# A change to a kernel

A Trainium2 kernel in Tile. Each change is traced through the code before it is run; then its result is given, and at the end why.

## The inputs

From the reference program:

~~~python
kernel_name = 'mk_gps_d1_gnn_r16_1fc262'
~~~

The reference program's inputs, by name, type and shape:

~~~text
x: float32 [3125, 256]
src: int32 [100000]
dst: int32 [100000]
L0_gnn_theta_w: float32 [256, 256]
L0_gnn_theta_b: float32 [256]
L0_gnn_phi_w: float32 [256, 256]
L0_gnn_phi_b: float32 [256]
L0_mix_w_qkv: float32 [1536, 256]
L0_mix_w_out: float32 [256, 512]
L0_mix_b_out: float32 [256]
L0_ffn_Wr: float32 [256, 8]
L0_ffn_br: float32 [8]
L0_ffn_ln_g: float32 [8, 256]
L0_ffn_ln_b: float32 [8, 256]
L0_ffn_W1: float32 [8, 256, 1024]
L0_ffn_b1: float32 [8, 1024]
L0_ffn_W2: float32 [8, 1024, 256]
L0_ffn_b2: float32 [8, 256]
~~~

## The kernel

This version passes the check below. Parts that the changes do not touch are left out, as marked.

~~~python
from contextlib import ExitStack
import concourse.bass as bass
import concourse.tile as tile
from concourse import mybir
from concourse._compat import with_exitstack
from concourse.masks import make_identity
F32 = mybir.dt.float32
BF16 = mybir.dt.bfloat16
I32 = mybir.dt.int32
I16 = mybir.dt.int16
U32 = mybir.dt.uint32
AF = mybir.ActivationFunctionType
OP = mybir.AluOpType
AX = mybir.AxisListType
PSUM = bass.MemoryType.PSUM
DRAM = bass.MemoryType.DRAM
P = 128
N = 3125
NT = 25
NP = NT * P
TAIL = N - (NT - 1) * P
D = 256
NE = 100000
T = 782
EP = P * T
HEADS, DH = 8, 64
INNER = HEADS * DH
E = 8
H = 1024
FC = H // P
DENSE = (5, 6, 7, 0, 1, 2, 3, 4)
SM = 4 + FC
EPS = 1e-5
NEG = -1.0e38
GROUPS = ((12, 25), (5, 12), (1, 5), (0, 1))
STEPS = (240, 195, 194, 126)
CAPS = (512, 256, 176)
LOT = (256, 256, 176)
G = len(GROUPS)
# ... lines 40 to 45 stand in the diff
LAG, STORED, PER_MIX = 6, 4, 6
PER_TILE = (5, 7, 4)
TICK = 1.25
ROWS = 256
KEYS = 391
KR = EP // KEYS
DUMP = NP
MAGIC = 1597463007.0
@with_exitstack
def gps_layer(ctx: ExitStack, tc: tile.TileContext, x, src, dst, thetaT, phiT, gbias, wq, wkvT,
              woT, bout, wr, br, small, w12, b2, out):
    nc = tc.nc
    keep = ctx.enter_context(tc.tile_pool(name="keep", bufs=1))
    dram = ctx.enter_context(tc.tile_pool(name="dram", bufs=1, space=DRAM))
    clock = {"now": 0.0, "edges": 0, "tasks": 0, "pe": 0.0}
    def on_pe(us):
        clock["pe"] = max(clock["pe"], clock["now"]) + us / TICK
    def row_index(ap):
        return bass.IndirectOffsetOnAxis(ap=ap, axis=0)
    issued = []
    ahead = []
    def behind(now):
        for a in now:
# ... lines 69 to 74 left out
    def move(queue, to, of):
        now = queue.dma_start(to, of)
        if moved:
            tc.add_manual_dep(now.ins, moved[-1].ins.name, mybir.DependencyInfo(
                mybir.DependencyClass.NoSync, mybir.DependencyReason.DATA), reason="issue order")
        moved[:] = [now]
    def gather(to, table, index):
        got = nc.gpsimd.indirect_dma_start(out=to, out_offset=None, in_=table, in_offset=row_index(index))
# ... lines 83 to 95 left out
    ident = keep.tile([P, P], F32, name="ident")
    make_identity(nc, ident)
    win = ExitStack()
    wide = win.enter_context(tc.tile_pool(name="win", bufs=WN))
    mm = win.enter_context(tc.tile_pool(name="mm", bufs=2, space=PSUM))
    early = ExitStack()
    ea = early.enter_context(tc.tile_pool(name="early", bufs=1))
    apart = keep.tile([P, P], F32, name="apart")
    nc.gpsimd.iota(apart, pattern=[[1, P]], base=0, channel_multiplier=-1, allow_small_or_imprecise_dtypes=True)
    before = keep.tile([P, P], F32, name="before")
    nc.vector.tensor_scalar(before, apart, 0.0, None, op0=OP.is_gt)
# ... lines 107 to 112 left out
    following = to_next(ea, apart)
    one_less = ea.tile([P, P], F32, name="one_less")
    nc.vector.tensor_scalar(one_less, apart, 1.0, None, op0=OP.is_equal)
    wraps_b = ea.tile([P, P], F32, name="wraps_b")
    nc.vector.tensor_scalar(wraps_b, apart, float(1 - P), None, op0=OP.is_equal)
    ones = keep.tile([P, P], F32, name="ones")
    nc.vector.memset(ones, 1.0)
    count = keep.tile([P, E], F32, name="count")
    nc.gpsimd.iota(count, pattern=[[1, E]], base=0, channel_multiplier=0, allow_small_or_imprecise_dtypes=True)
    one_h = keep.tile([P, 1], BF16, name="one_h")
    nc.vector.memset(one_h, 1.0)
    node = keep.tile([P, NT], F32, name="node")
    nc.gpsimd.iota(node, pattern=[[P, NT]], base=0, channel_multiplier=1, allow_small_or_imprecise_dtypes=True)
    lane = node[:, 0:1]
    eps = keep.tile([P, 1], F32, name="eps")
    nc.vector.memset(eps, EPS)
    real = keep.tile([P, 1], F32, name="real")
    nc.vector.tensor_scalar(real, lane, float(TAIL), None, op0=OP.is_lt)
    dstI = ea.tile([P, T], I32, name="dstI")
    srcI = keep.tile([P, T], I32, name="srcI")
    cut = keep.tile([P, T], F32, name="cut")
    x_sb = keep.tile([P, NT, D], F32, name="x_sb")
    SPLIT = GROUPS[0][0]
    xn_lo = keep.tile([P, SPLIT, D], F32, name="xn_lo")
    xn_hi = keep.tile([P, NT - SPLIT, D], F32, name="xn_hi")
    def xn2(i):
        return xn_lo[:, i, :] if i < SPLIT else xn_hi[:, i - SPLIT, :]
    def xnT(i, c=None):
        rows = xn2(i).rearrange("p (c k) -> p c k", c=2)
        return rows if c is None else rows[:, c, :]
    end_i = keep.tile([P, NT], I32, name="end_i")
# ... lines 144 to 150 stand in the diff
    sm = keep.tile([P, SM, E], F32, name="sm")
    table = keep.tile([P, 1], F32, name="table")
    no_edge = keep.tile([P, FIRST, NT], F32, name="no_edge")
    bad = keep.tile([P, 2 * G - 1], F32, name="bad")
    share = keep.tile([P, 2, NT], F32, name="share")
    slot_i = keep.tile([P, 2, NT], I32, name="slot_i")
    from_i = keep.tile([P, 2, NT], I32, name="from_i")
    full = keep.tile([P, E], F32, name="full")
    nc.vector.memset(bad, 0.0)
    def rows_of(of, g):
        n = STEPS[g] if g < G else REST
        return of[P * COL[g]:P * (COL[g] + n)].rearrange("(p t) -> p t", t=n)
    x_rows = x[0:(NT - 1) * P].rearrange("(i p) d -> p i d", p=P)
    def load_x():
        nc.vector.memset(x_sb[:, NT - 1, :], 0.0)
        for i0 in range(0, NT - 1, 6):
            move(nc.sync, x_sb[:, i0:i0 + 6, :], x_rows[:, i0:i0 + 6, :])
        move(nc.sync, x_sb[0:TAIL, NT - 1, :], x[(NT - 1) * P:N])
    def moments(pool, of, n):
        st = pool.tile([P, nc.vector.BN_STATS_DIM], F32, name=f"st{n}")
        nc.vector.bn_stats(st, of)
        mv = pool.tile([P, nc.vector.BN_AGGR_DIM], F32, name=f"mv{n}")
        nc.vector.bn_aggr(mv, st)
# ... lines 174 to 203 stand in the diff
            for stage, ago in stages:
                if 0 <= k - ago < len(pieces):
                    next(pieces[k - ago], None)
    def search(pool, work, ps, flat):
        table = flat.rearrange("(r t) -> r t", t=KEYS)
        ends = work.tile([P, 2], I32, name="ends")
        with nc.allow_non_contiguous_dma(reason="one edge of each run"):
            for k in range(2):
                move(nc.sync, ends[:, k:k + 1], table[k * P:(k + 1) * P, KEYS - 1:KEYS])
        ends_f = work.tile([P, 2], F32, name="ends_f")
        nc.vector.tensor_copy(ends_f, ends)
        row = work.tile([P, NP], I16, name="row")
        nc.gpsimd.iota(row, pattern=[[1, NP]], base=0, channel_multiplier=0)
        past_p = ps.tile([P, NT, 2], F32, name="past_p")
        for k in range(2):
            past = work.tile([P, NP], BF16, name="past")
            nc.vector.tensor_scalar(past, row, ends_f[:, k:k + 1], None, op0=OP.is_le)
            for i in range(NT):
                nc.tensor.matmul(past_p[:, i, k:k + 1], past[:, i * P:(i + 1) * P], one_h, start=True, stop=True)
        run = pool.tile([P, NT], F32, name="run")
        nc.vector.tensor_reduce(run, past_p, AX.X, OP.add)
        keys = {}
        def fetch():
# ... lines 227 to 232 left out
    def places(pool, ps, run, keys, bound, following):
# ... lines 234 to 248 left out
        for (i0, i1), most in bound:
            nc.vector.scalar_tensor_tensor(end_i[:, i0:i1], has[:, i0:i1], float(most), has[:, i0:i1], op0=OP.is_le,
                                           op1=OP.mult)
    def borders(pool, ps, firsts, lasts, ok, following):
# ... lines 253 to 263 left out
        to = pool.tile([P, n], F32, name="to")
        nc.vector.tensor_tensor(to, fl[:, 1, 0:n], next_p, OP.not_equal)
        nc.vector.tensor_scalar(to, to, ok, None, op0=OP.mult)
        valid = pool.tile([P, n], F32, name="valid")
        nc.vector.tensor_scalar(valid, fl[:, 1, 0:n], 0.0, None, op0=OP.is_ge)
        nc.vector.tensor_tensor(to, to, valid, OP.mult)
        dump = pool.tile([P, 1], F32, name="dump")
        nc.vector.tensor_scalar(dump, lane, float(DUMP), None, op0=OP.add)
        nc.vector.tensor_scalar(valid, fl[:, 1, 0:n], dump, None, op0=OP.subtract)
        nc.vector.tensor_tensor(to, to, valid, OP.mult)
        nc.vector.tensor_scalar(to, to, dump, None, op0=OP.add)
        nc.vector.tensor_tensor(to_node[:, 0:n, :], to[:, :, None].to_broadcast([P, n, NT]),
                                node[:, None, :].to_broadcast([P, n, NT]), OP.subtract)
        new = pool.tile([P, P], F32, name="new")
        rows = pool.tile([P, 2, P], F32, name="rows")
        for g in range(n):
            rows_p = ps.tile([P, 2, P], F32, name="mm")
            for k in range(2):
                nc.tensor.transpose(rows_p[:, k, :], fl[:, k, g:g + 1].to_broadcast([P, P]), ident)
# ... lines 283 to 296 left out
    def fold(g, j, t, last):
        if last is not None:
            nc.vector.scalar_tensor_tensor(g[:, j, :], last, cut[:, t:t + 1], g[:, j, :], op0=OP.add, op1=OP.max)
        return g[:, j, :]
    def carry(pool, ps, g, last, chain, carried):
        lt_p = ps.tile([P, 2, P], F32, name="mm")
        for c in range(2):
            nc.tensor.transpose(lt_p[:, c, :], last[:, c * P:(c + 1) * P], ident)
        on_pe(0.7)
        yield 3 if g < G - 1 else 1
        st = pool.tile([P, 2, P], F32, name="ct", bufs=2)
        for c in range(2):
            nc.vector.tensor_tensor_scan(st[:, c, :], through[:, g, :], lt_p[:, c, :],
                                         chain[0][:, c, P - 1:P] if chain else 0.0, op0=OP.add, op1=OP.max)
        chain[:] = [st]
        yield 2 if g < G - 1 else 1
        cr_p = ps.tile([P, D], F32, name="mm")
        for c in range(2):
            nc.tensor.transpose(cr_p[:, c * P:(c + 1) * P], st[:, c, :], ident)
        on_pe(0.7)
        yield 3 if g < G - 1 else 1
        cr = pool.tile([P, D + 1], F32, name=f"cr{g}", bufs=1)
        nc.vector.memset(cr[:, D:D + 1], 1.0)
        nc.vector.tensor_copy(cr[:, 0:D], cr_p)
        carried[g] = cr
    def last_rows(work, i, table):
# ... lines 323 to 338 stand in the diff
        nc.vector.tensor_scalar(v, v, -0.5, None, op0=OP.mult)
        for _ in range(3):
            t = work.tile([P, 2], F32, name="root_t")
            nc.vector.tensor_mul(t, y, y)
            nc.vector.tensor_mul(t, t, v)
            nc.vector.scalar_tensor_tensor(y, t, 1.5, y, op0=OP.add, op1=OP.mult)
        return y
    def token_tile(work, ps, i, r1, slices, carried, top, top_i, newton=False, then=None,
                   also=None, at_once=None):
        xi = x_sb[:, i, :]
        def after(ticks):
            return min(ticks, at_once) if at_once else ticks
        picks = []
        for g in slices:
            picks.append(work.tile([P, P], F32, name="oh", bufs=G))
            nc.vector.tensor_scalar(picks[-1], apart, to_node[:, g, i:i + 1], None, op0=OP.is_equal)
        yield after(3)
        if also is not None:
            while "rows" not in also:
                yield 0.5
            nc.vector.tensor_max(r1, r1, also["rows"])
            nc.vector.tensor_max(r1[0:FIRST, :], r1[0:FIRST, :], also["first"])
        r2 = ps.tile([P, D + 1], F32, name="am")
# ... lines 362 to 367 left out
        none = work.tile([P, 1], F32, name="none")
        nc.vector.tensor_scalar(none, r2[:, D:D + 1], -1.0, -NEG, op0=OP.add, op1=OP.mult)
        nc.vector.scalar_tensor_tensor(r1, r2[:, 0:D], none, r1, op0=OP.add, op1=OP.max)
        nc.vector.tensor_add(r1, r1, xn2(i))
# ... lines 372 to 374 left out
        mean, var = moments(work, xi, 1)
        rs = work.tile([P, 2], F32, name="rs1")
        nc.vector.tensor_scalar(rs[:, 0:1], var, EPS, None, op0=OP.add)
        nc.vector.reciprocal(rs[:, 1:2], rs[:, 0:1])
        nc.vector.tensor_scalar(rs[:, 1:2], rs[:, 1:2], var, EPS, op0=OP.mult, op1=OP.add)
        if newton:
            rs = roots(work, rs)
            yield 1
        else:
            nc.scalar.activation(rs, rs, AF.Sqrt)
            yield after(4)
            nc.vector.reciprocal(rs, rs)
        off = work.tile([P, 1], F32, name="off")
        nc.vector.scalar_tensor_tensor(off, mean, -1.0, rs[:, 0:1], op0=OP.mult, op1=OP.mult)
        xt = work.tile([P, D], F32, name="xt")
        nc.scalar.activation(xt, xi, AF.Identity, bias=off, scale=rs[:, 0:1])
        if then:
            both = work.tile([P, 1], F32, name="both")
            nc.vector.tensor_mul(both, rs[:, 0:1], rs[:, 1:2])
            normalize(xn2(i), xi, mean, both)
            then()
        else:
            nc.scalar.activation(xn2(i), xt, AF.Copy, scale=rs[:, 1:2])
        yield after(3)
        tr = ps.tile([P, 2, P], F32, name="mm")
        for c in range(2):
            nc.tensor.transpose(tr[:, c, :], xt[:, c * P:(c + 1) * P], ident)
        on_pe(0.6)
        yield after(3)
        xtT = work.tile([P, 2, P], F32, name="xtT", bufs=1)
        nc.scalar.copy(xtT, tr)
        yield after(2)
        lg = ps.tile([P, E], F32, name="mm")
        nc.tensor.matmul(lg, ones[0:1, :], br_sb, start=True, stop=False)
# ... lines 409 to 414 left out
    def shares(ro, i0, i1, top, top_i, made, wait=0):
        nt = i1 - i0
        s0, s1 = share[:, 0, i0:i1], share[:, 1, i0:i1]
        nc.vector.tensor_sub(s1, top[:, :, 0], top[:, :, 1])
        if not wait:
            nc.scalar.activation(s1, s1, AF.Tanh, scale=0.5)
# ... lines 421 to 423 left out
        for k in range(2):
            nc.vector.tensor_tensor(pick[:, k], which[:, :, k:k + 1].to_broadcast([P, nt, E]),
                                    count[:, None, :].to_broadcast([P, nt, E]), OP.is_equal)
        made.append(pick)
        if wait:
            yield wait
            nc.scalar.activation(s1, s1, AF.Tanh, scale=0.5)
# ... lines 431 to 433 left out
    def slots(ro, ps, g, half, i0, i1, pick, taken):
        first, cap = GROUPS[g][0], CAPS[g]
        of_group = (GROUPS[g][1] - first) * P
        nt = i1 - i0
        took = ro.tile([P, nt, E], F32, name="took")
        nc.vector.tensor_add(took, pick[:, 0], pick[:, 1])
        if i1 == NT:
# ... lines 441 to 443 left out
        nc.tensor.matmul(cnt_p[:, 1], ones, took, start=True, stop=True)
# ... lines 445 to 467 left out
        nc.vector.tensor_reduce(bad[:, 1 + 2 * g + half:2 + 2 * g + half], lost.rearrange("p i e -> p (i e)"), AX.X, OP.add)
# ... lines 469 to 471 left out
        nc.vector.tensor_tensor(rank, rank, base[:, None, :].to_broadcast([P, nt, E]), OP.add)
        dump = ro.tile([P, nt], F32, name="dump2")
        nc.vector.tensor_scalar(dump, node[:, i0:i1], float(E * cap - first * P), None, op0=OP.add)
        away = ro.tile([P, nt, E], F32, name="away")
        nc.vector.tensor_tensor(away, dump[:, :, None].to_broadcast([P, nt, E]), rank, OP.subtract)
# ... lines 477 to 480 left out
        nc.vector.tensor_tensor(mine, pick, rank[:, None, :, :].to_broadcast([P, 2, nt, E]), OP.mult)
        slot_f = ro.tile([P, 2, nt], F32, name="slot_f")
        nc.vector.tensor_reduce(slot_f, mine, AX.X, OP.add)
        nc.vector.tensor_scalar(from_i[:, :, i0:i1], slot_f, float(E * cap), None, op0=OP.min)
# ... lines 485 to 487 left out
        nc.vector.tensor_copy(slot_i[:, :, i0:i1], slot_f)
    def rows_in(i):
        return P if i < NT - 1 else TAIL
    HALF = FC * D
# ... lines 492 to 495 left out
    def load_w(pool, e, queue, parts=None):
        w = pool.tile([P, 2 * HALF], F32, name="w")
        if parts is None:
            move(queue, w, w12[e])
        else:
            for k in range(0, 2 * HALF, HALF // 2):
                part = slice(k, k + HALF // 2)
                parts.append(lambda part=part: move(queue, w[:, part], w12[e, :, part]))
        return first_of(w[:, 0:HALF]), second_of(w[:, HALF:2 * HALF])
    class Units:
        def __init__(self, ps, act, whole=False):
            self.ps, self.act, self.behind, self.whole = ps, act, None, whole
        def run(self, e, w1t, xe, w2t, done, between, parts, part):
            n = parts * part
            hT = []
            for f in range(FC):
# ... lines 512 to 515 left out
                nc.scalar.activation(hT[f][:, 0:n], hp[:, 0:n], AF.Gelu, bias=sm[:, 4 + f, e:e + 1])
# ... lines 517 to 523 left out
        def second(self, f):
            if self.behind is None:
# ... lines 526 to 544 left out
    class Stream:
        def __init__(self, wts, act, ps):
            self.wts, self.act, self.ps = wts, act, ps
            self.lots, self.through, self.open = [], set(), True
            self.held = {}
# ... lines 550 to 558 left out
        def at(self, to):
            return xn_hi[:, 4 * to:4 * to + 4, :]
# ... lines 561 to 563 left out
        def rows(self, v):
            if 2 * v < len(self.lots) and ("xs", v) not in self.held:
                xs = self.held["xs", v] = self.at(v % 2)
                to, of = self.as_two(xs, v), self.two(xs_d, v)
                if self.lots[2 * v][0] == G - 2 and self.lots[2 * v][1] == 0:
                    for k in range(2):
                        move(nc.scalar, to[:, k], of[:, k])
                else:
                    move(nc.scalar, to, of)
        def turn(self, u):
            if ("xs", u // 2) in self.held and ("tr", u) not in self.held:
                tr = self.held["tr", u] = self.ps.tile([P, 2, ROWS], F32, name="trf", bufs=1)
                n = self.half(u)
                for c in range(2):
                    for r in range(2):
                        nc.tensor.transpose(tr[:, c, r * n:(r + 1) * n],
                                            self.held["xs", u // 2][0:n, u % 2 * 2 + r, c * P:(c + 1) * P],
                                            ident[0:n, 0:n])
                on_pe(1.2)
        def scaled(self, u):
            if ("tr", u) in self.held and ("xe", u) not in self.held:
                e = self.lots[u][1]
                xe = self.held["xe", u] = self.act.tile([P, 2, ROWS], F32, name="xe")
                for c in range(2):
                    n = 2 * self.half(u)
                    nc.scalar.activation(xe[:, c, 0:n], self.held["tr", u][:, c, 0:n], AF.Identity,
                                         bias=sm[:, 2 + c, e:e + 1], scale=sm[:, c, e:e + 1])
        def next_w(self, q, parts=None):
            if q < (G - 1) * E:
                self.held["w", q] = load_w(self.wts, q % E, nc.scalar, parts)
# ... lines 594 to 596 left out
        def go(self):
# ... lines 598 to 602 left out
            while True:
                if u == len(self.lots):
# ... lines 605 to 609 left out
                    if G - 3 in self.through:
                        nc.scalar.activation(table, eps, AF.Sqrt)
                    while u == len(self.lots):
                        yield 1
                if ("xe", u) not in self.held:
# ... lines 615 to 625 left out
                def done(r, yp, u=u, ys=ys):
                    g, e, h = self.lots[u]
                    n = self.half(u)
                    nc.tensor.matmul(yp[0:n, :], ident[0:E, e:e + 1].to_broadcast([E, n]), b2_sb, start=False, stop=True)
                    nc.scalar.copy(ys[0:n, u % 2 * 2 + r, :], yp[0:n, :])
                    if u % 2 and r:
                        move(nc.scalar, self.two(ys_d, u // 2), self.as_two(ys, u // 2))
# ... lines 633 to 644 left out
                w1t, w2t = self.held["w", q]
                if u + 1 == len(self.lots) and not self.open:
                    clock["last lot"] = True
                for _ in units.run(e, w1t, self.held["xe", u], w2t, done, between, 2, self.half(u)):
                    yield room()
                u += 1
            for k in range(3):
                dense_w[DENSE[k]] = self.held["w", q - 2 + k]
# ... lines 653 to 658 left out
    def dense_tile(act, ps, mm, i, shared, w, next_w, order=range(E), ready=None):
        tr = mm.tile([P, 2, P], F32, name="mm")
        for c in range(2):
            nc.tensor.transpose(tr[:, c, :], xn2(i)[:, c * P:(c + 1) * P], ident)
        xT = act.tile([P, 2, P], F32, name="xT", bufs=1)
        nc.vector.tensor_copy(xT, tr)
        held = {}
        def scaled(k):
            if k < E:
                e = order[k]
                held["xe", e] = act.tile([P, 2, ROWS], F32, name="xe")
                for c in range(2):
                    nc.vector.tensor_scalar(held["xe", e][:, c, 0:P], xT[:, c, :], sm[:, c, e:e + 1],
                                            sm[:, 2 + c, e:e + 1], op0=OP.mult, op1=OP.add)
        if ready is not None:
# ... lines 674 to 677 left out
        while ready is not None and "through" not in ready:
            yield 1
        o = act.tile([P, D], F32, name="o", bufs=1)
        def second_bias():
            bt_p = mm.tile([E, P], F32, name="mm")
            nc.tensor.transpose(bt_p, full, ident)
            bt = act.tile([E, P], F32, name="bt", bufs=1)
            nc.vector.tensor_copy(bt, bt_p)
            held["bt"] = bt
        def add_bias():
            bb = mm.tile([P, D], F32, name="mm")
            nc.tensor.matmul(bb, held["bt"], b2_sb, start=True, stop=True)
            nc.vector.tensor_add(x_sb[:, i, :], x_sb[:, i, :], bb)
        units = Units(ps, act, True)
        for k, e in enumerate(order):
# ... lines 693 to 699 left out
                between.update({3: second_bias, 5: add_bias})
            if k > 1:
                between[1] = lambda k=k: (next_w(k - 2), scaled(k + 1))
            while k == 1 and not shared:
                yield 1
            for _ in units.run(e, w[e][0], held["xe", e], w[e][1], done, between, 1, P):
                yield 1
        nc.vector.tensor_add(o, o, x_sb[:, i, :])
        for _ in units.last():
            yield 1
        n = rows_in(i)
        move(nc.sync, out[i * P:i * P + n, :], o[0:n])
    def all_of(steps):
        for _ in steps:
            pass
    ET = mybir.EngineType
    by_hand = ExitStack()
    by_hand.enter_context(tc.manual_schedule(engines={ET.PE, ET.DVE, ET.Activation, ET.SP}))
    first = ExitStack()
    work = first.enter_context(tc.tile_pool(name="first", bufs=3))
    once = first.enter_context(tc.tile_pool(name="once", bufs=1))
    ps1 = first.enter_context(tc.tile_pool(name="first_p", bufs=2, space=PSUM))
    ps0 = first.enter_context(tc.tile_pool(name="past_p", bufs=1, space=PSUM))
# ... lines 723 to 739 stand in the diff
    move(nc.scalar, wkv, wkvT.rearrange("(c p) e -> p c e", p=P))
    mixp = early.enter_context(tc.tile_pool(name="mix", bufs=2))
    p1 = early.enter_context(tc.tile_pool(name="p1", bufs=1, space=PSUM))
# ... lines 743 to 754 stand in the diff
        move(nc.scalar, sm, small)
        low = ea.tile([1, D], F32, name="low")
        nc.vector.memset(low, NEG)
# ... lines 758 to 768 stand in the diff
        for g, cap in enumerate(CAPS):
            move(nc.scalar, ys_d[g][E * cap:E * cap + 1, :], zero[0:1, 0, :])
            n = LOT[g] // 2
            fill = xs_d[g][0:E * cap].rearrange("(e p t) d -> e p t d", p=n, e=E)
            for e in range(E):
                yield 6
                move(nc.scalar, fill[e], zero[0:n].to_broadcast([n, cap // n, D]))
    def order():
        for g in range(1, G):
            cuts(dstI, COL[g], COL[g + 1])
            yield 1
        n = G + 1
        fl = ea.tile([P, 2, n + 1], F32, name="fl")
        for g in range(n):
            end = COL[g + 1] if g < G else T
            nc.vector.tensor_copy(fl[:, 0, g:g + 1], dstI[:, COL[g]:COL[g] + 1])
            nc.vector.tensor_copy(fl[:, 1, g + 1:g + 2], dstI[:, end - 1:end])
        nc.vector.memset(fl[:, 1, 0:1], float(N))
        yield 1
        prev_p = mm.tile([P, n], F32, name="mm")
        nc.tensor.matmul(prev_p, one_less, fl[:, 1, 1:n + 1], start=True, stop=False)
        nc.tensor.matmul(prev_p, wraps_b, fl[:, 1, 0:n], start=False, stop=True)
        rises = ea.tile([P, T - 1], BF16, name="rises")
        nc.vector.tensor_tensor(rises, dstI[:, 1:T], dstI[:, 0:T - 1], OP.is_gt)
        yield 1
        nc.vector.tensor_reduce(bad[:, 0:1], rises, AX.X, OP.add)
        yield 1
        flag = ea.tile([P, 2 * n], F32, name="flag")
# ... lines 797 to 801 left out
        rise = ea.tile([P, 1], F32, name="rise")
        nc.vector.tensor_reduce(rise, flag, AX.X, OP.add)
# ... lines 804 to 806 left out
        nc.tensor.matmul(all_p, ones, bad[:, 0:1], start=True, stop=True)
# ... lines 808 to 812 left out
        yield from borders(ea, mm, firsts, lasts, ok, following)
# ... lines 814 to 816 left out
        yield from places(ea, mm, run, keys, [(GROUPS[g], P * COL[g + 1]) for g in range(G)], following)
    def first_nodes():
        part = ea.tile([P, REST], I32, name="part")
        nc.vector.tensor_scalar(part, srcI[:, COL[G]:T], P - 1, None, op0=OP.bitwise_and)
        low = ea.tile([P, REST], F32, name="of_lane")
        nc.vector.tensor_scalar(low, part, lane, None, op0=OP.subtract)
        part = ea.tile([P, REST], I32, name="part")
        nc.vector.tensor_scalar(part, srcI[:, COL[G]:T], 7, None, op0=OP.logical_shift_right)
        high = ea.tile([P, REST], F32, name="of_tile")
        nc.vector.scalar_tensor_tensor(high, dstI[:, COL[G]:T], float(NT), part, op0=OP.mult, op1=OP.add)
        nc.vector.tensor_scalar(high, high, lane, None, op0=OP.subtract)
        yield 1
        counts = no_edge.rearrange("p k i -> p (k i)")
        some = 7
        for t0 in range(0, REST, some):
            n = min(some, REST - t0)
            ones_of = []
            for name, at, width in (("lanes", low, P), ("tiles", high, FIRST * NT)):
                ones_of.append(ea.tile([P, some, width], BF16, name=name))
                nc.vector.tensor_tensor(ones_of[-1][:, 0:n, :], apart[:, None, 0:width].to_broadcast([P, n, width]),
                                        at[:, t0:t0 + n, None].to_broadcast([P, n, width]), OP.is_equal)
                yield 2
            count_p = mm.tile([P, FIRST * NT], F32, name="mm")
            for t in range(n):
                nc.tensor.matmul(count_p, ones_of[0][:, t, :], ones_of[1][:, t, :], start=(t == 0), stop=(t == n - 1))
            yield 3
            if t0 == 0:
                nc.vector.tensor_copy(counts, count_p)
            else:
                nc.vector.tensor_tensor(counts, counts, count_p, OP.add)
        nc.vector.tensor_scalar(counts, counts, 0.5, NEG, op0=OP.is_lt, op1=OP.mult)
    dots_p = p1.tile([P, 4, P], F32, name="dots_p")
    def mixer_weights():
        wm = ea.tile([P, 2 * 2 * HEADS], F32, name="wm")
        wkv_h = wkv.rearrange("p c (h e) -> p (c h) e", e=DH)
# ... lines 852 to 857 stand in the diff
            for c in range(2):
                nc.tensor.matmul(kv[:, k, :], xnT(i, c), wkv[:, c, k * INNER:(k + 1) * INNER],
# ... lines 860 to 868 stand in the diff
        yield 2
        rs = mixp.tile([P, 2 * HEADS], F32, name="rsk")
        nc.scalar.activation(rs, var, AF.Sqrt, bias=eps, scale=1.0 / DH)
# ... lines 872 to 878 stand in the diff
        yield 3
        knf = kn.rearrange("p h e -> p (h e)")
        for r in range(4):
            nc.tensor.matmul(dots_p[:, r, :], vn[:, r * P:(r + 1) * P], knf[:, r * P:(r + 1) * P],
                             start=(i == 0 and r == 0), stop=(i == NT - 1), skip_group_check=True)
    def mixer_product():
        yield 6
        dt = ea.tile([P, 4, P], F32, name="dt")
        nc.vector.memset(dt, 0.0)
        for s in range(2):
            half = slice(s * DH, (s + 1) * DH)
            nc.vector.tensor_scalar(dt[half, :, half], dots_p[half, :, half], 1.0 / N, None, op0=OP.mult)
        yield 1
        gs = ea.tile([P, 4, D], F32, name="gs")
        for r in range(4):
            gp = mm.tile([P, D], F32, name="mm")
            nc.tensor.matmul(gp, dt[:, r, :], wo_sb[:, r, :], start=True, stop=True)
            yield 2
            nc.scalar.copy(gs[:, r, :], gp)
        for c in range(2):
            mp = mm.tile([P, D], F32, name="mm")
            for r in range(4):
                nc.tensor.matmul(mp, wq_sb[:, r, c * P:(c + 1) * P], gs[:, r, :], start=(r == 0), stop=(r == 3))
            yield 3
            nc.scalar.copy(am_w[:, c, D:2 * D], mp)
    tasks = []
    def start(task, at=None):
        clock["tasks"] += 1
        tasks.append([clock["now"] if at is None else at, clock["tasks"], task])
    def tick():
        while True:
# ... lines 910 to 914 left out
            wait = next(one[2], None)
            if wait is None:
# ... lines 917 to 931 left out
    class Both:
        def tile(self, shape, dt, name):
            return (at_hand["amp"] if name == "am" else mm).tile(shape, dt, name=name)
# ... lines 935 to 940 left out
    def dispatch(g, half, i0, i1, top, top_i, taken):
        ro = at_hand["route"]
        while not all(i in routed for i in range(i0, i1)) or len(taken) < half:
# ... lines 944 to 946 left out
        at = i0 - GROUPS[g][0]
        rest = shares(ro, i0, i1, top[:, at:at + i1 - i0, :], top_i[:, at:at + i1 - i0, :], made,
                      15 if g == G - 2 and half == 0 else 0)
        start(rest, clock["now"] + next(rest))
        yield from slots(ro, mm, g, half, i0, i1, made[0], taken)
        yield 1 if g == G - 2 else 14
        put = []
        for i in range(i0, i1):
            n = rows_in(i)
            for k in range(2):
                put.append((xs_d[g][:], slot_i[0:n, k, i:i + 1], xn2(i)[0:n]))
        scatter(*put)
    def group(g):
        i0, i1 = GROUPS[g]
        ro = at_hand["route"]
        top = ro.tile([P, i1 - i0, E], F32, name="top")
        top_i = ro.tile([P, i1 - i0, E], U32, name="top_i")
# ... lines 964 to 984 left out
        half = (i0 + i1 + 1) // 2
        waiting = [dispatch(g, 0, i0, half, top, top_i, taken), dispatch(g, 1, half, i1, top, top_i, taken)]
        for one in waiting:
            start(one)
        for i in range(i0, i1):
            start(routed_tile(i, last_rows(at_hand["tok"], i, rows), slices, carried, top[:, i - i0, :],
                              top_i[:, i - i0, :], newton=g == 1, at_once=2 if g == G - 2 else None))
# ... lines 992 to 994 left out
        while any(t[2] is one for t in tasks for one in waiting):
# ... lines 996 to 1004 left out
    odd = keep.tile([1, 1], I32, name="odd")
    def verdict():
        sum_p = mm.tile([1, 2 * G - 1], F32, name="mm")
        nc.tensor.matmul(sum_p, ones[:, 0:1], bad, start=True, stop=True)
        yield 4
        odd_f = keep.tile([1, 1], F32, name="odd_f")
        nc.vector.tensor_reduce(odd_f, sum_p, AX.X, OP.add)
# ... lines 1012 to 1017 left out
    def dense_half(e, k, to, queue=nc.sync):
        move(queue, to, w12[e, :, k * HALF:(k + 1) * HALF])
        dense_w.setdefault(e, {})[k] = (first_of, second_of)[k](to)
# ... lines 1021 to 1025 left out
    def first_maxima():
        i0 = GROUPS[1][0]
        of_k = xn_lo[:, i0:i0 + FIRST, :]
        b_rows = b_d.rearrange("(i p) d -> p i d", p=P)
        def bring(i):
            if i < NT:
                move(nc.sync, xn_lo[:, SPLIT - 2 + i % 2, :], b_rows[:, i, :])
# ... lines 1033 to 1048 left out
        for c in range(2):
            tr = mm.tile([P, FIRST, P], F32, name="mm")
            for k in range(FIRST):
                nc.tensor.transpose(tr[:, k, :], of_k[:, k, c * P:(c + 1) * P], ident)
            on_pe(1.2)
            yield 4
            nc.vector.tensor_reduce(most[:, c, :], tr, AX.X, OP.max)
            yield 2
        rows_p = mm.tile([FIRST, 2, P], F32, name="mm")
        for c in range(2):
            nc.tensor.transpose(rows_p[:, c, :], most[:, c, :], ident)
# ... lines 1060 to 1067 left out
    def last_ends():
# ... lines 1069 to 1076 left out
        nc.tensor.transpose(row_p, end_f.to_broadcast([P, P]), ident)
# ... lines 1078 to 1080 left out
        nc.vector.tensor_scalar(row, row_p, run_at, None, op0=OP.subtract)
# ... lines 1082 to 1086 left out
        for j in range(KEPT):
            nc.tensor.matmul(here_p, end_ones(j), ones[:, 0:1], start=(j == 0), stop=(j == KEPT - 1))
# ... lines 1089 to 1094 left out
    def pick_ends(j, rows):
        if j == 0:
            ends["p"] = at_hand["amp"].tile([P, D + 1], F32, name="am")
        nc.tensor.matmul(ends["p"][:, 0:D], end_ones(j), rows, start=(j == 0), stop=(j == KEPT - 1))
        on_pe(0.5)
        if j == KEPT - 1:
            yield 1.5
            ends["rows"] = at_hand["tok"].tile([P, D], F32, name="kept", bufs=1)
            nc.scalar.activation(ends["rows"], ends["p"][:, 0:D], AF.Identity, bias=ends["none"])
        yield 1
    def combine(g, i, nt):
# ... lines 1106 to 1114 left out
        for t in range(nt):
            for k, also in enumerate((x_sb[:, i + t, :], rows[0][:, t, :])):
# ... lines 1117 to 1120 left out
        to = out[i * P:i * P + n] if nt == 1 else out[i * P:(i + nt) * P].rearrange("(t p) d -> p t d", p=P)
        move(nc.sync, to, rows[1][0:n, 0, :] if nt == 1 else rows[1])
    def combines(g):
        i0, i1 = GROUPS[g]
        whole = i1 - (i1 == NT)
        for i in range(i0, whole, W // 2):
# ... lines 1127 to 1129 left out
        if i1 == NT:
# ... lines 1131 to 1137 left out
    def more_weights():
        for k in range(2):
            to = wide.tile([P, HALF], F32, name="g")
            nc.vector.memset(to[:, 0:1], 0.0)
            dense_half(1, k, to)
        while "last lot" not in clock:
            yield 1
        to = xn_hi[:, 0:FC, :].rearrange("p i d -> p (i d)")
        nc.vector.memset(to[:, 0:1], 0.0)
        dense_half(0, 1, to)
# ... lines 1148 to 1154 left out
    def folding():
        for g in range(G):
            last = None
            rows = s_d[1 + P * COL[g]:1 + P * COL[g + 1], :].rearrange("(p t) d -> p t d", t=STEPS[g])
            for w, (t0, n) in enumerate(starts(g)):
# ... lines 1160 to 1165 left out
                if g < G - 1 or t0 + n < STEPS[g]:
                    move(nc.sync, rows[:, t0:t0 + n, :], wins[g, w][:, 0:n, :])
# ... lines 1168 to 1210 left out
    with tc.If(wrong > 0), tc.tile_pool(name="general", bufs=1) as ge:
        flat_d = dram.tile([EP], I32, name="flat_d")
        dstI = ge.tile([P, T], I32, name="dstI")
        with tc.tile_pool(name="sort", bufs=1) as so, tc.tile_pool(name="sort_w", bufs=2) as sw, \
                tc.tile_pool(name="sort_p", bufs=1, space=PSUM) as ps:
# ... lines 1216 to 1230 left out
            for step in range(2):
# ... lines 1232 to 1238 left out
                for v in range(kinds):
                    eq = sw.tile([P, T], F32, name="eq")
                    nc.vector.tensor_scalar(eq, key, float(v), None, op0=OP.is_equal)
                    nc.vector.tensor_reduce(num[:, v:v + 1], eq, AX.X, OP.add)
# ... lines 1243 to 1245 left out
                nc.tensor.matmul(tot_p[:, 0:kinds], ones, num[:, 0:kinds], start=True, stop=True)
# ... lines 1247 to 1249 left out
                nc.vector.tensor_tensor_scan(base[:, 0:kinds], ones[:, 0:kinds], tot[:, 0:kinds], 0.0,
# ... lines 1251 to 1257 left out
                    nc.vector.tensor_scalar(eq, key, float(v), None, op0=OP.is_equal)
                    run_ = sw.tile([P, T], F32, name="run")
                    nc.vector.tensor_tensor_scan(run_, all1, eq, base[:, v:v + 1], op0=OP.mult, op1=OP.add)
                    nc.vector.tensor_mul(run_, run_, eq)
                    nc.vector.tensor_add(pos, pos, run_)
                nc.vector.tensor_copy(posI, pos)
                rec_d = dram.tile([EP, 2], I32, name=f"rec_d{step}")
                for t in range(T):
                    scatter((rec_d[:], posI[:, t:t + 1], rec[:, t, :]))
                nc.sync.dma_start(rec, rec_d.rearrange("(p t) k -> p t k", p=P))
            nc.vector.tensor_scalar(dstI, rec[:, :, 0], -1.0, float(N - 1), op0=OP.mult, op1=OP.add)
            nc.vector.tensor_copy(srcI, rec[:, :, 1])
            nc.sync.dma_start(flat_d.rearrange("(p t) -> p t", p=P), dstI)
        load_x()
        with tc.tile_pool(name="again", bufs=1) as ag, tc.tile_pool(name="again_w", bufs=2) as aw, \
                tc.tile_pool(name="again_mm", bufs=2, space=PSUM) as ps, \
                tc.tile_pool(name="again_p", bufs=1, space=PSUM) as ps1:
            run, keys, run_keys = search(ag, ag, ps1, flat_d)
            run_keys()
            following = to_next(ag, apart)
            all_of(places(ag, ps, run, keys, [((0, NT), EP)], following))
            yes = ag.tile([P, 1], F32, name="yes")
            nc.vector.memset(yes, 1.0)
# ... lines 1281 to 1287 stand in the diff
            for t0 in range(0, T, W):
                n = min(W, T - t0)
                g = aw.tile([P, W, D], F32, name="g")
                for j in range(n):
                    gather(g[:, j, :], b_d[:], srcI[:, t0 + j:t0 + j + 1])
                for j in range(n):
                    last = fold(g, j, t0 + j, last)
                nc.sync.dma_start(rows[:, t0:t0 + n, :], g[:, 0:n, :])
            carried = {}
            all_of(carry(keep, ps, 0, last, [], carried))
        with tc.tile_pool(name="all", bufs=2) as al, tc.tile_pool(name="all_w", bufs=2) as aw, \
                tc.tile_pool(name="all_p", bufs=2, space=PSUM) as ps, \
                tc.tile_pool(name="all_mm", bufs=1, space=PSUM) as pm:
            for i in range(NT):
                top = al.tile([P, 1, E], F32, name="top")
                top_i = al.tile([P, 1, E], U32, name="top_i")
                all_of(token_tile(al, pm, i, last_rows(al, i, s_d[:]), (0,), carried, top[:, 0, :], top_i[:, 0, :]))
                made = []
                all_of(shares(al, i, i + 1, top, top_i, made))
                w = {}
                def next_w(e):
                    if e + 3 < E:
                        w[e + 3] = load_w(aw, e + 3, nc.sync)
# ... lines 1311 to 1313 left out
                all_of(dense_tile(al, ps, pm, i, made, w, next_w))
def kernel(x, src, dst, L0_gnn_theta_w, L0_gnn_theta_b, L0_gnn_phi_w, L0_gnn_phi_b, L0_mix_w_qkv,
# ... lines 1316 to 1325 left out
    arrays = {
# ... lines 1327 to 1331 left out
        "gbias": np.concatenate([a(L0_gnn_theta_b), a(L0_gnn_phi_b)])[None],
        "wq": qkv[:INNER],
        "wkvT": qkv[INNER:].T,
        "woT": a(L0_mix_w_out).T,
        "bout": a(L0_mix_b_out)[None],
# ... lines 1337 to 1345 left out
    args = [nc.dram_tensor(k, v.shape, mybir.dt.from_np(v.dtype), kind="ExternalInput").ap()
# ... lines 1347 to 1351 left out
~~~

## The check

Each version is built for the chip and then run in the instruction-level simulator with its race detector on. The run must end, and the outputs must be finite and agree with the reference within bounds. A version can fail by a data race, a semaphore race, a deadlock, NaN or inf, wrong values, a read of memory that it has not written, or a refusal by the build. The simulator fills memory that was never written with NaN and refuses most reads of bytes that still belong to an earlier tile. Tile gives a tile its slot at its first write; tiles of one tag take their slots in the order in which the code first writes them, while other ready work may be reordered; a deadlock over slots is found when the kernel is built.

## Change 1, to the kernel above

~~~diff
--- before.py
+++ after.py
@@ -40,6 +40,7 @@
 COL = [sum(STEPS[:g]) for g in range(G + 1)]
 FIRST = 4
 REST = T - COL[G]
+STORES = (0, 5, 10, 15, 20, 23, NT)
 W = 8
 WN = 5
 KEPT = 6
@@ -144,7 +145,9 @@
     to_node = keep.tile([P, G, NT], F32, name="to_node")
     through = keep.tile([P, G, P], BF16, name="through")
     am_w = keep.tile([P, 2, 2 * D], F32, name="am_w")
-    bias = keep.tile([1, 2 * D], F32, name="bias")
+    bias = keep.tile([P, 2 * D], F32, name="bias")
+    std = keep.tile([P, NT], F32, name="std")
+    rs_x = keep.tile([P, NT], F32, name="rs_x")
     wr_sb = keep.tile([P, 2, E], F32, name="wr_sb")
     br_sb = keep.tile([1, E], F32, name="br_sb")
     b2_sb = keep.tile([E, D], F32, name="b2_sb")
@@ -174,30 +177,37 @@
         return mv[:, 0:1], mv[:, 1:2]
     def normalize(to, of, mean, rs):
         nc.vector.tensor_scalar(to, of, mean, rs, op0=OP.subtract, op1=OP.mult)
-    def norm_stages(work, ps, i, wb=None, b_rows=None, held=None):
-        mean, var = moments(work, x_sb[:, i, :], 0)
-        rs = work.tile([P, 1], F32, name="rs")
-        nc.scalar.activation(rs, var, AF.Sqrt, bias=eps)
-        yield
-        nc.vector.reciprocal(rs, rs)
-        xn = work.tile([P, D], F32, name="xn")
-        normalize(xn, x_sb[:, i, :], mean, rs)
+    def of_x(work, ps, i):
+        st = work.tile([P, nc.vector.BN_STATS_DIM], F32, name="st0")
+        nc.vector.bn_stats(st, x_sb[:, i, :])
+        mv = work.tile([P, nc.vector.BN_AGGR_DIM], F32, name="mv0")
+        nc.vector.bn_aggr(mv, st)
+        nc.vector.tensor_copy(std[:, i:i + 1], mv[:, 1:2])
         tr = ps.tile([P, 2, P], F32, name="tr")
         for c in range(2):
-            nc.tensor.transpose(tr[:, c, :], xn[:, c * P:(c + 1) * P], ident)
+            nc.tensor.transpose(tr[:, c, :], x_sb[:, i, c * P:(c + 1) * P], ident)
         yield
         nc.scalar.copy(xnT(i), tr)
+    def deviations(i0, i1):
+        nc.scalar.activation(std[:, i0:i1], std[:, i0:i1], AF.Sqrt, bias=eps)
         yield
-        if wb is not None:
-            bp = ps.tile([P, D], F32, name="bp")
-            for c in range(2):
-                nc.tensor.matmul(bp, xnT(i, c), wb[:, c, :], start=(c == 0), stop=(c == 1))
-            yield
-            if i % 5 == 0:
-                held["bt"] = work.tile([P, 5, D], F32, name="bt", bufs=2)
-            nc.scalar.copy(held["bt"][:, i % 5, :], bp)
-            if i % 5 == 4:
-                move(nc.sync, b_rows[:, i - 4:i + 1, :], held["bt"])
+        nc.vector.reciprocal(rs_x[:, i0:i1], std[:, i0:i1])
+    def of_sources(work, ps, i, wb, b_rows, held):
+        bp = ps.tile([P, D], F32, name="bp")
+        for c in range(2):
+            nc.tensor.matmul(bp, xnT(i, c), wb[:, c, :], start=(c == 0), stop=(c == 1))
+        yield
+        i0 = max(k for k in STORES if k <= i)
+        if i == i0:
+            held["bt"] = work.tile([P, 5, D], F32, name="bt", bufs=2)
+        nc.scalar.activation(held["bt"][:, i - i0, :], bp, AF.Copy, scale=rs_x[:, i:i + 1])
+        if i + 1 in STORES:
+            move(nc.sync, b_rows[:, i0:i + 1, :], held["bt"][:, 0:i + 1 - i0, :])
+    def centred(w, p):
+        for c in range(2):
+            nc.tensor.matmul(p, ones, w[:, c, :], start=(c == 0), stop=(c == 1))
+        nc.vector.scalar_tensor_tensor(w, p[:, None, :].to_broadcast([P, 2, p.shape[-1]]), -1.0 / D, w, op0=OP.mult,
+                                       op1=OP.add)
     def skewed(pieces, stages):
         pieces = list(pieces)
         for k in range(len(pieces) + max(ago for _, ago in stages)):
@@ -323,16 +333,18 @@
         r1 = work.tile([P, D], F32, name="r1", bufs=4)
         gather(r1, table, end_i[:, i:i + 1])
         return r1
+    diag = keep.tile([P, 2, P], F32, name="diag")
     def without_edges(ps, i):
+        nc.scalar.activation(diag[:, i % 2, :], ident, AF.Copy, scale=std[:, i:i + 1])
         am = ps.tile([P, 2 * D], F32, name="mm")
-        nc.tensor.matmul(am, ones[0:1, :], bias, start=True, stop=False)
+        nc.tensor.matmul(am, diag[:, i % 2, :], bias, start=True, stop=False)
         for c in range(2):
             nc.tensor.matmul(am, xnT(i, c), am_w[:, c, :], start=False, stop=False)
-        nc.tensor.matmul(am[:, D:2 * D], ident, x_sb[:, i, :], start=False, stop=True)
+        nc.tensor.matmul(am[:, D:2 * D], diag[:, i % 2, :], x_sb[:, i, :], start=False, stop=True)
         on_pe(3.1)
         yield 3
-        nc.scalar.copy(xn2(i), am[:, 0:D])
-        nc.scalar.copy(x_sb[:, i, :], am[:, D:2 * D])
+        for to, k in ((xn2(i), 0), (x_sb[:, i, :], 1)):
+            nc.scalar.activation(to, am[:, k * D:(k + 1) * D], AF.Copy, scale=rs_x[:, i:i + 1])
     def roots(work, v):
         y = work.tile([P, 2], F32, name="root")
         nc.vector.tensor_scalar(y.bitcast(I32), v.bitcast(I32), -0.5, MAGIC, op0=OP.mult, op1=OP.add)
@@ -723,17 +735,44 @@
     wb = once.tile([P, 2, D], F32, name="wb")
     move(nc.scalar, am_w[:, :, 0:D], thetaT.rearrange("(c p) o -> p c o", p=P))
     move(nc.scalar, wb, phiT.rearrange("(c p) o -> p c o", p=P))
+    am_b = once.tile([1, 3 * D], F32, name="am_b")
+    move(nc.scalar, am_b[:, 0:D], bout)
+    move(nc.scalar, am_b[:, D:3 * D], gbias)
     run, keys, run_keys = search(ea, once, ps0, dst)
     load_x()
+    run_keys()
     nc.vector.tensor_sub(wb, wb, am_w[:, :, 0:D])
     for g in range(G + 1):
         of_slice = slice(COL[g], COL[g + 1] if g < G else T)
         move(nc.sync, srcI[:, of_slice], rows_of(src, g))
         move(nc.sync, dstI[:, of_slice], rows_of(dst, g))
-    run_keys()
     b_rows = b_d.rearrange("(i p) d -> p i d", p=P)
     b_held = {}
-    skewed((norm_stages(work, ps1, i, wb, b_rows, b_held) for i in range(NT)), ((4, 5), (3, 4), (2, 3), (1, 2), (0, 0)))
+    tiles = [of_x(work, ps1, i) for i in range(NT)]
+    by_five = [deviations(i, i + 5) for i in range(0, NT, 5)]
+    sources = [of_sources(work, ps1, i, wb, b_rows, b_held) for i in range(NT)]
+    lead = 7
+    for k in range(NT + lead + 1):
+        if 0 <= k - lead - 1:
+            next(sources[k - lead - 1], None)
+        if 0 <= k - 1 < NT:
+            next(tiles[k - 1], None)
+        if k < NT:
+            next(tiles[k], None)
+        for ago in (1, 0):
+            if k - ago < NT and (k - ago) % 5 == 4:
+                next(by_five[(k - ago) // 5], None)
+        if k == 2:
+            centred(wb, ps1.tile([P, D], F32, name="bp"))
+        if 0 <= k - lead < NT:
+            next(sources[k - lead], None)
+    nc.vector.tensor_add(am_b[:, D:2 * D], am_b[:, D:2 * D], am_b[:, 2 * D:3 * D])
+    bias_p = ps1.tile([P, 2 * D], F32, name="tr")
+    for k in range(2):
+        nc.tensor.matmul(bias_p[:, k * D:(k + 1) * D], ones[0:1, :], am_b[:, (1 - k) * D:(2 - k) * D],
+                         start=True, stop=True)
+    centred(am_w[:, :, 0:D], ps1.tile([P, D], F32, name="bp"))
+    nc.scalar.copy(bias, bias_p)
     first.close()
     ea = early.enter_context(tc.tile_pool(name="early2", bufs=1))
     wkv = ea.tile([P, 2, 2 * INNER], F32, name="wkv")
@@ -743,12 +782,10 @@
     p2 = early.enter_context(tc.tile_pool(name="p2", bufs=2, space=PSUM))
     wq_sb = ea.tile([P, INNER // P, D], F32, name="wq_sb")
     wo_sb = ea.tile([P, INNER // P, D], F32, name="wo_sb")
+    wq_m = ea.tile([P, INNER // P], F32, name="wq_m")
     ok = ea.tile([P, 1], F32, name="ok")
     cuts(dstI, 0, STEPS[0])
     def loads():
-        am_b = ea.tile([1, 3 * D], F32, name="am_b")
-        move(nc.scalar, am_b[:, 0:D], bout)
-        move(nc.scalar, am_b[:, D:3 * D], gbias)
         move(nc.scalar, wr_sb, wr.rearrange("(c p) e -> p c e", p=P))
         move(nc.scalar, br_sb, br)
         move(nc.scalar, b2_sb, b2)
@@ -758,11 +795,14 @@
         zero = ea.tile([P, 1, D], F32, name="zero")
         nc.vector.memset(zero, 0.0)
         yield 20
-        nc.vector.tensor_add(bias[:, 0:D], am_b[:, D:2 * D], am_b[:, 2 * D:3 * D])
-        nc.vector.tensor_copy(bias[:, D:2 * D], am_b[:, 0:D])
         move(nc.scalar, wq_sb, wq.rearrange("(r p) d -> p r d", p=P))
         move(nc.scalar, wo_sb, woT.rearrange("(r p) o -> p r o", p=P))
-        yield 10
+        yield 8
+        for r in range(4):
+            nc.vector.tensor_reduce(wq_m[:, r:r + 1], wq_sb[:, r, :], AX.X, OP.add)
+        nc.vector.tensor_scalar(wq_m, wq_m, 1.0 / D, None, op0=OP.mult)
+        yield 2
+        nc.vector.tensor_tensor(wq_sb, wq_sb, wq_m[:, :, None].to_broadcast([P, 4, D]), OP.subtract)
         move(nc.scalar, s_d[0:1, :], low)
         kept = s_d[1 + P * COL[G - 1]:1 + P * COL[G], :].rearrange("(p t) d -> p t d", t=STEPS[G - 1])
         move(nc.scalar, kept[:, STEPS[G - 1] - KEPT:STEPS[G - 1], :], zero.to_broadcast([P, KEPT, D]))
@@ -852,6 +892,9 @@
         nc.vector.tensor_reduce(wm, wkv_h, AX.X, OP.add)
         nc.vector.tensor_scalar(wm, wm, 1.0 / DH, None, op0=OP.mult)
         nc.vector.tensor_tensor(wkv_h, wkv_h, wm[:, :, None].to_broadcast([P, 4 * HEADS, DH]), OP.subtract)
+        kv = p2.tile([P, 2, INNER], F32, name="kv")
+        for k in range(2):
+            centred(wkv[:, :, k * INNER:(k + 1) * INNER], kv[:, k, :])
     def mixer(i):
         kv = p2.tile([P, 2, INNER], F32, name="kv")
         for k in range(2):
@@ -860,9 +903,10 @@
                                  start=(c == 0), stop=(c == 1))
         yield 6
         sq = mixp.tile([P, 2 * HEADS, DH], F32, name="sq")
-        nc.scalar.activation(sq, kv.rearrange("p k (h e) -> p (k h) e", e=DH), AF.Square)
+        nc.scalar.activation(sq, kv.rearrange("p k (h e) -> p (k h) e", e=DH), AF.Square,
+                             scale=rs_x[:, i:i + 1])
         vn = mixp.tile([P, INNER], F32, name="vn")
-        nc.scalar.copy(vn, kv[:, 1, :])
+        nc.scalar.activation(vn, kv[:, 1, :], AF.Copy, scale=rs_x[:, i:i + 1])
         yield 3
         var = mixp.tile([P, 2 * HEADS], F32, name="var")
         nc.vector.tensor_reduce(var, sq, AX.X, OP.add)
@@ -872,7 +916,8 @@
         yield 2
         nc.vector.reciprocal(rs, rs)
         both = mixp.tile([P, HEADS], F32, name="both")
-        nc.vector.tensor_mul(both, rs[:, 0:HEADS], rs[:, HEADS:2 * HEADS])
+        nc.vector.scalar_tensor_tensor(both, rs[:, 0:HEADS], rs_x[:, i:i + 1], rs[:, HEADS:2 * HEADS], op0=OP.mult,
+                                       op1=OP.mult)
         kn = mixp.tile([P, HEADS, DH], F32, name="kn")
         nc.vector.tensor_tensor(kn, kv[:, 0, :].rearrange("p (h e) -> p h e", e=DH),
                                 both[:, :, None].to_broadcast([P, HEADS, DH]), OP.mult)
@@ -1281,7 +1326,8 @@
             all_of(borders(ag, ps, [dstI[:, 0:1]], [dstI[:, T - 1:T]], yes, following))
             cuts(dstI, 0, T)
             for i in range(NT):
-                all_of(norm_stages(aw, ps1, i))
+                all_of(of_x(aw, ps1, i))
+                all_of(deviations(i, i + 1))
                 all_of(without_edges(ps, i))
             rows = s_d[1:1 + EP, :].rearrange("(p t) d -> p t d", t=T)
             last = None
~~~

### Trace

Step 1, the hunks in order.
- Constants: `STORES = (0, 5, 10, 15, 20, 23, NT)`.
- Keep tiles: `bias` becomes [P, 2D]; `std` and `rs_x`, each [P, NT], are new.
- `norm_stages` is split into `of_x`, `deviations`, `of_sources` and `centred`. Tags are st0, mv0, tr, bp and bt; the `xn` tag goes.
- `without_edges`: a new `diag` [P, 2, P] in keep; both evacuations scaled by `rs_x`.
- Start phase: `am_b` moves to `once`, `run_keys()` moves up, and a new software-pipelined loop, `bias_p` on tag tr and two `centred` calls appear.
- `loads`: `wq_m` row means are subtracted from `wq_sb`.
- `mixer_weights` and `mixer`: wkv centred, `rs_x` applied to sq, vn and both.
- General branch: `of_x`, then `deviations(i, i + 1)`.

Step 2, the algebra. Does the folded norm equal the old one? The old rows were (x - mean)·rs. With W less its column mean over the D inputs, x(W - mean W) = (x - mean)W, and the scale by rs follows. `centred` sums over both c and all partitions with `ones`, then computes p·(-1/D) + w. The operands are one PSUM and one SBUF tensor, so the skill's limit of one PSUM tensor input for VectorE holds. Equal.

Step 3, `without_edges`. `diag` is ident times std, so the products add std·bias and std·x; `scale=rs_x[:, i:i + 1]` brings these back to bias and x. `bias` needs all 128 partitions, and `ones[0:1, :]` against `am_b` gives that. For k=0 the columns are am_b[D:2D], the summed gnn bias; for k=1 they are am_b[0:D], bout. Both `start=True` calls share one bank, but the skill's PSUM page says the flag clears bits, not data, and neither half accumulates afterwards. `bias_p` is 512 fp32, exactly one 2 KiB bank. `diag[:, i % 2, :]` is rewritten by a later tile, after the matmuls of tile i in program order. This closes, provided std and rs_x hold what their names say.

Step 4, the mixer. sq is (rs_x·kv)², vn is rs_x·v, and both carries one rs_x for k. Each factor appears once. `wq_sb` is centred over D along its free axis, the input dimension of the product `wq_sb[:, r, c*P:(c+1)*P]`. The values agree.

Step 5, space and operands. Keep grows by `diag` (1 KiB) and two 100-byte tiles; the full total cannot be formed from the printed lines. PSUM in this phase: mm 2, tr 2, bp 2, past_p 1, which is 7 of 8 banks. `AF.Copy` with a [P, 1] scale already stands in `token_tile`. The body of `run_keys` is left out, so its move can only be checked as far as its inputs go: `run` is made inside `search`, which comes before it.

Step 6, the source side of the loop, lead = 7.
- k=2: `centred(wb, ...)`.
- k=7: sources[0] does its matmul.
- k=8: sources[0] evacuates with rs_x[:, 0:1], then sources[1] starts.
- k=20: sources[12] evacuates, sources[13] starts.
- k=32: sources[24] evacuates.
For i=22, i0=20, and i+1=23 lies in STORES, so three rows go out. For i=24, i0=23 and two rows go out. bt has 5 rows, enough. The intended reciprocal for i's group comes at k = 5·(i//5)+5, at most i+5, ahead of i+8. The indices here are guarded by `0 <=`.

Step 7, the deviation side. The lines are

`for ago in (1, 0):`
`    if k - ago < NT and (k - ago) % 5 == 4:`
`        next(by_five[(k - ago) // 5], None)`

Is there a lower bound on k - ago? The neighbouring conditions have `0 <= k - 1 < NT` and `0 <= k - lead < NT`; this one has none. Trip k=0, ago=1: k - ago = -1. -1 < 25 is true. In Python (-1) % 5 is 4, so the second test is true as well. (-1) // 5 is -1, so the call is `next(by_five[-1], None)`, and the list has five entries, so this is by_five[4] = deviations(20, 25).

The first stage of that generator is emitted at k=0: `nc.scalar.activation(std[:, 20:25], std[:, 20:25], AF.Sqrt, bias=eps)`.

Who has written std[:, 20:25] by then? The only writer is `nc.vector.tensor_copy(std[:, i:i + 1], mv[:, 1:2])` in `of_x`. At k=0 only tiles[0] has run its first stage, which wrote column 0. Columns 20 to 24 are written at k=20 to 24. No memset of `std` is in the diff. ScalarE therefore reads five columns that nothing has written; the simulator holds NaN there.

Step 8, could the scheduler move it behind the writes? The tracked dependencies run the other way: the activation both reads and writes these columns, so the later tensor_copy into them is ordered after it. The phase also runs under `tc.manual_schedule` with ET.Activation and ET.DVE. No later write can precede the read.

Step 9, the other trips, to see what the early step leaves behind.
- k=4, ago=0: 4 % 5 == 4, by_five[0] does Sqrt on 0:5; tiles[4] has just written column 4.
- k=5, ago=1: its reciprocal.
- k=14, ago=0: by_five[2] does Sqrt on 10:15; k=15 does the reciprocal.
- k=24, ago=0: by_five[4] is already past its first stage, so this call emits `nc.vector.reciprocal(rs_x[:, 20:25], std[:, 20:25])`, with std holding the raw variance.
- k=25, ago=1: the generator is exhausted and returns None.
Tiles 20 to 24 thus get 1/var in place of 1/sqrt(var + eps). In tile 24 rows 53 to 127 of x are zero by `nc.vector.memset(x_sb[:, NT - 1, :], 0.0)`, so var is 0, its reciprocal is inf, and `AF.Copy` scales a zero by inf to NaN. These are later consequences of the same slip.

Step 10, the remaining places. The general branch calls `deviations(i, i + 1)` to completion right after `of_x`, so std is written first there. `am_b` is loaded before the loop and read after it, inside `first`. The `wq_m` reduction follows the wq load by a tracked dependency. Nothing in these precedes step 7.

Step 11, weighing. The unwritten read at trip k=0 occurs on every schedule, and it is the second call of the new loop. The NaN and wrong scale on tiles 20 to 24 come after it. The forecast is a failure on a read of never-written `std[:, 20:25]`; a NaN report from the same instruction is the nearest alternative.

Verdict before the run: it reads memory that it has not written, or goes out of bounds (chance of passing: 2 in 100).

### Result

The version read memory that it had not written, or went out of bounds.

~~~text
RuntimeError: Attempt to read data for sbuf tensor std_117 (id: 30) accessed memory that's uninitialized
~~~

## Trying a fix

Step 7 found this fault: the uninitialized tensor `std_117` is `std`, whose columns 20 to 24 the Sqrt of `by_five[-1]` reads at k = 0, ago = 1. The repair has to supply the missing lower bound on `k - ago`, which also restores the stage order of step 9.

~~~diff
--- before.py
+++ after.py
@@ -761,5 +761,5 @@
             next(tiles[k], None)
         for ago in (1, 0):
-            if k - ago < NT and (k - ago) % 5 == 4:
+            if 0 <= k - ago < NT and (k - ago) % 5 == 4:
                 next(by_five[(k - ago) // 5], None)
         if k == 2:
~~~

With the bound, `by_five[4]` emits its Sqrt at k = 24, after `of_x` has written column 24, and its reciprocal at k = 25; `sources[20]` first scales by `rs_x` at k = 28. Every group then has one Sqrt and one reciprocal in order. The patch adds no space. What remains is a fault the early stop hid, such as rounding in the uncentred products. The traced algebra and counts make passing likely. Chance of passing: 85 in 100.

The patched version passed the check.

The patched version passed, which confirms the missing bound; it was not run on a chip. The patch cures the fault: the last group gets its Sqrt and its reciprocal after its variances are written. It adds no wait beyond those of the last group's Sqrt on its own variances and of its reciprocal on that Sqrt, which the change intended, and takes back no part of the change. The loop's other lagged indices are already bounded below, so no other printed place needs mending.

## Why change 1 failed

The deciding rule is Python's: the remainder by a positive number is never negative, even for a negative number, and a negative index counts from the end of a list. The check's refusal of an unwritten read made it show.

Before the change these lines were protected twice. `skewed` tests `0 <= k - ago < len(pieces)` before it advances a generator, and `norm_stages` took its Sqrt from the tile's own `var`, made in the same stage.

A chip would be harmed too, by the code (not run): `rs_x` for tiles 20 to 24 would be 1/var, which mis-scales, among others, the rows stored through `b_rows`.

The trace in hindsight. The forecast before the first run was right. Step 7 decided it.

One claim in it is too wide: "The only writer is" the `tensor_copy` in `of_x`. The Sqrt in `deviations` writes `std` in place as well, as step 8 itself says. The Sqrt reads those columns first, so the finding stands.

The result settles the unwritten read. Step 9's later 1/var and NaN were not seen in a run; they belong to the same slip, and by the code the patched version lacks them. Step 5 left the `run_keys` body and the full keep total unseen, and step 8 leaned partly on `tc.manual_schedule`, whose behaviour is not printed. The patched version settles the first two for the check; the failing run's message settles the third, since the read did come before the writes.

To carry over. When a loop is rewritten as a software pipeline in Python, evaluate every lagged index at the first trips: without a lower bound a negative value can pass a modulo test and select a generator from the end of the list, spending its stage early.
